# A change to a kernel

A Trainium2 kernel in raw Bass. Each change is traced through the code before it is run; then its result is given, and at the end why.

## The inputs

From the reference program:

~~~python
kernel_name = 'mk_conv_seq_d1_conv_nchw256_r4_8aa79f'
~~~

The reference program's inputs, by name, type and shape:

~~~text
x: float32 [16, 64, 16, 16]
L0_conv_norm1_g: float32 [64]
L0_conv_norm1_b: float32 [64]
L0_conv_in_w: float32 [192, 64]
L0_conv_in_b: float32 [192]
L0_conv_out_w: float32 [64, 64]
L0_conv_out_b: float32 [64]
L0_conv_proj_w: float32 [64, 64]
L0_conv_proj_b: float32 [64]
L0_conv_norm2_g: float32 [64]
L0_conv_norm2_b: float32 [64]
L0_conv_fc1_w: float32 [256, 64]
L0_conv_fc1_b: float32 [256]
L0_conv_fc2_w: float32 [64, 256]
L0_conv_fc2_b: float32 [64]
~~~

## The kernel

This version passes the check below.

~~~python
from contextlib import ExitStack
import numpy as np
import concourse.bass as bass
from concourse import mybir
F32 = mybir.dt.float32
F32R = mybir.dt.float32r
ALU = mybir.AluOpType
ACT = mybir.ActivationFunctionType
AX = mybir.AxisListType
B, C, HH, WW = 16, 64, 16, 16
WIN, SHIFT = 8, 4
HEADS = 8
D = C // HEADS
HIDDEN = 4 * C
EPS = 1e-6
P = 128
TOK = HH * WW
TILES = B // 2
L = WIN * WIN
BLK = TOK // P
GRP = BLK * 2
SLOTS = 4
RG = SLOTS * D
M2 = HIDDEN // P
STEP = 2 * TOK
STEPS = TILES // 2
ALL = TILES * TOK
QB = 4
VB = 5
AHEAD = 3
NV = 10
B1, BQK, QS, BV, OUTB, PROJB, B2, FC2B, FC1B = 0, 1, 2, 3, 4, 5, 6, 7, 8
E_VEC = P
E_SEL = E_VEC + NV
E_SPREAD = E_SEL + 8
E_ONES = E_SPREAD + 16
E_SLOT = E_ONES + 2
E_ROW = E_SLOT + SLOTS
E_G1 = E_ROW + 2
E_IN = E_G1 + 2
EARLY = E_IN + 3 * C
LATE = HIDDEN + M2 * C + 2 * P + C
def swin_block_kernel(nc, x_tok_d, x_ch_d, early_d, late_d, out_d):
    ctx = ExitStack()
    with ctx:
        def sb(name, shape, dtype=F32):
            return ctx.enter_context(nc.sbuf_tensor(name, shape, dtype))
        def bank(name, n=1):
            return ctx.enter_context(nc.psum_tensor(name, [P, n, 512], F32))
        def sem(name):
            return ctx.enter_context(nc.semaphore(name))
        x_tok = sb("x_tok", [P, ALL])
        x_ch = sb("x_ch", [P, ALL])
        early = sb("early", [P, EARLY])
        late = sb("late", [P, LATE])
        ident = early[:, 0:P]
        vec = early[:, E_VEC:E_VEC + NV]
        sel8 = early[:, E_SEL:E_SEL + 8]
        spread16 = early[:, E_SPREAD:E_SPREAD + 16]
        ones2 = early[:, E_ONES:E_ONES + 2]
        slot_mask = early[:, E_SLOT:E_SLOT + SLOTS]
        row_mask = early[:, E_ROW:E_ROW + 2]
        g1 = early[:, E_G1:E_G1 + 1]
        g2 = early[:, E_G1 + 1:E_G1 + 2]
        w_in_t = early[:, E_IN:EARLY]
        w_fc1_t = late[:, 0:HIDDEN]
        w_fc2_t = late[:, HIDDEN:HIDDEN + M2 * C]
        w_v_x = late[0:C, HIDDEN + M2 * C:HIDDEN + M2 * C + P]
        out_w_x = late[0:C, HIDDEN + M2 * C + P:HIDDEN + M2 * C + 2 * P]
        proj_w_t = late[0:C, HIDDEN + M2 * C + 2 * P:LATE]
        mean_w = sb("mean_w", [C, P])
        w_scaled = sb("w_scaled", [P, 3 * C])
        w_qkv = sb("w_qkv", [P, 3 * C])
        b_qk = sb("b_qk", [P, 1])
        b_v = sb("b_v", [P, 1])
        w_out = sb("w_out", [P, 2, C])
        b_out = sb("b_out", [P, 1])
        w_fc1_s = sb("w_fc1_s", [P, HIDDEN])
        w_fc1 = sb("w_fc1", [P, HIDDEN])
        b_fc1 = sb("b_fc1", [P, M2])
        minus_sel = sb("minus_sel", [P, 4, 2, L], F32R)
        zeros = sb("zeros", [P, P])
        stats1 = sb("stats1", [P, 2, GRP, 6])
        mv1 = sb("mv1", [P, 2, GRP, 2])
        var1 = sb("var1", [P, 2, GRP])
        rstd1 = sb("rstd1", [P, 2, GRP])
        minus_half = sb("minus_half", [P, GRP])
        xhat = sb("xhat", [P, 2, TOK])
        xn = sb("xn", [P, 2, TOK])
        qk = sb("qk", [P, QB, 2, TOK])
        masked = sb("masked", [P, QB, SLOTS, 2, TOK])
        vz = sb("vz", [P, VB, 2, BLK, HEADS, 4 * D])
        row_max = sb("row_max", [P, 32])
        max_t = sb("max_t", [P, 32])
        max_x = sb("max_x", [P, 2, 512], F32R)
        probs = sb("probs", [P, 2, 1024])
        sums = sb("sums", [P, 16, 32])
        recip = sb("recip", [P, 16, 2])
        attn_tok = sb("attn_tok", [P, 16, 16])
        attn = sb("attn", [P, TOK])
        y_all = sb("y_all", [P, ALL])
        y_sq = sb("y_sq", [P, TOK])
        y_msq = sb("y_msq", [P, BLK, 2])
        y_var = sb("y_var", [P, BLK, 2])
        rstd2 = sb("rstd2", [P, BLK, 2])
        z_all = sb("z_all", [P, ALL])
        hidden = sb("hidden", [P, 2, M2, 2, STEP])
        result = sb("result", [P, 2, STEP])
        ps_s = bank("ps_s", 2)
        ps_t = bank("ps_t", 2)
        ps_m = bank("ps_m", 2)
        ps_u = bank("ps_u")
        ps_o = bank("ps_o")
        ps_h = [ps_s, ps_m]
        early_loaded = sem("early_loaded")
        late_loaded = sem("late_loaded")
        xch_loaded = sem("xch_loaded")
        zeros_set = sem("zeros_set")
        half_set = sem("half_set")
        mean_w_set = sem("mean_w_set")
        masked_zeroed = [sem(f"masked_zeroed{i}") for i in range(QB)]
        vz_zeroed = sem("vz_zeroed")
        vz_set = sem("vz_set")
        bias_product_done = sem("bias_product_done")
        b_qk_made = sem("b_qk_made")
        w_in_scaled = sem("w_in_scaled")
        w_in_mean_done = sem("w_in_mean_done")
        w_qkv_made = sem("w_qkv_made")
        minus_sel_made = sem("minus_sel_made")
        late_products_done = sem("late_products_done")
        late_weights_made = sem("late_weights_made")
        w_fc1_scaled = sem("w_fc1_scaled")
        w_fc1_mean_done = sem("w_fc1_mean_done")
        w_fc1_made = sem("w_fc1_made")
        x_stats_done = sem("x_stats_done")
        x_moments_done = sem("x_moments_done")
        x_var_done = sem("x_var_done")
        x_rstd_done = sem("x_rstd_done")
        x_scaled = sem("x_scaled")
        x_transposed = sem("x_transposed")
        xn_copied = sem("xn_copied")
        qkv_projected = sem("qkv_projected")
        qk_copied = sem("qk_copied")
        v_copied = sem("v_copied")
        k_masked_first = sem("k_masked_first")
        k_masked = [sem(f"k_masked{i}") for i in range(QB)]
        q_masked = [sem(f"q_masked{i}") for i in range(QB)]
        scores_done = sem("scores_done")
        max_found = sem("max_found")
        max_transposed = sem("max_transposed")
        max_spread = sem("max_spread")
        scores_shifted = sem("scores_shifted")
        probs_done = sem("probs_done")
        values_weighed = sem("values_weighed")
        sums_transposed = sem("sums_transposed")
        recip_done = sem("recip_done")
        attn_scaled = sem("attn_scaled")
        attn_done = sem("attn_done")
        out_projected = sem("out_projected")
        y_done = sem("y_done")
        y_squared = sem("y_squared")
        y_summed = sem("y_summed")
        y_msq_done = sem("y_msq_done")
        y_var_done = sem("y_var_done")
        y_rstd_done = sem("y_rstd_done")
        y_rstd_spread = sem("y_rstd_spread")
        z_done = sem("z_done")
        fc1_done = sem("fc1_done")
        gelu_done = sem("gelu_done")
        fc2_done = sem("fc2_done")
        result_done = sem("result_done")
        xtok_loaded = [sem(f"xtok_loaded{i}") for i in range(4)]
        stored = [sem(f"stored{s}") for s in range(STEPS)]
        XTOK = [(0, 1), (1, 2), (2, 4), (4, 8)]
        def xtok_load(k):
            return next(i for i, (a, b) in enumerate(XTOK) if a <= k < b)
        def tile_ok(k):
            return 0 <= k < TILES
        def tokens(k):
            return slice(k * TOK, (k + 1) * TOK)
        def spread_bank(k):
            return ps_m[:, 1, :] if k < TILES - 2 else ps_u[:, 0, :]
        block = ctx.enter_context(nc.Block())
        @block.sync
        def _(sp):
            def mask_heads(k, dst, src, done):
                b = k % QB
                sp.wait_ge(qk_copied, k + 1)
                if k < QB:
                    sp.wait_ge(masked_zeroed[k], 1)
                else:
                    sp.wait_ge(scores_shifted, 2 * (k - QB) + 2)
                for h in range(SLOTS):
                    sp.dma_start(masked[dst + h:dst + C:SLOTS, b, h], qk[src + h:src + C:SLOTS, b]).then_inc(done, 16)
            for i, (a, b) in enumerate(XTOK[:2]):
                sp.dma_start(x_tok[:, a * TOK:b * TOK], x_tok_d[:, a * TOK:b * TOK]).then_inc(xtok_loaded[i], 16)
            mask_heads(0, C, 0, q_masked[0])
            for k in range(1, TILES):
                mask_heads(k, 0, C, k_masked[k % QB])
                mask_heads(k, C, 0, q_masked[k % QB])
            for s in range(STEPS):
                sp.wait_ge(result_done, s + 1)
                sp.dma_start(out_d[:, s * STEP:(s + 1) * STEP], result[:, s % 2]).then_inc(stored[s], 16)
            for s in range(STEPS):
                sp.wait_ge(stored[s], 16)
        @block.tensor
        def _(pe):
            def warm_up(products):
                for _ in range(products):
                    nc.tensor.matmul(ps_t[:, 0, 0:P], zeros[:], zeros[:], start=True, stop=True)
            def x_transpose(k):
                pe.wait_ge(x_scaled, k + 1)
                if k >= 1:
                    pe.wait_ge(v_copied, 2 * k)
                for n in range(BLK):
                    ins = nc.tensor.transpose(ps_m[:, 0, n * P:(n + 1) * P],
                                              xhat[:, k % 2, n * P:(n + 1) * P], ident)
                ins.then_inc(x_transposed, 1)
            def project_qkv(k):
                pe.wait_ge(xn_copied, k + 1)
                if k >= AHEAD + 3:
                    pe.wait_ge(z_done, k - AHEAD - 2)
                for w in range(2):
                    r = slice(C * w, C * w + C)
                    for s in range(2):
                        nc.tensor.matmul(ps_m[C * s:C * s + C, w, 0:TOK], w_qkv[r, C * s:C * s + C], xn[r, k % 2, :],
                                         start=True, stop=True, tile_position=(C * w, C * s))
                for n in range(BLK):
                    for w in range(2):
                        r = slice(C * w, C * w + C)
                        for u in range(2):
                            t = slice((2 * n + u) * L, (2 * n + u + 1) * L)
                            ins = nc.tensor.matmul(ps_m[C * u:C * u + C, w, TOK + n * C:TOK + (n + 1) * C],
                                                   xn[r, k % 2, t], w_qkv[r, 2 * C:3 * C],
                                                   start=True, stop=True, tile_position=(C * w, C * u))
                ins.then_inc(qkv_projected, 1)
            def score_unit(ps, base, stationary, k, w, n, g, u):
                b = k % QB
                r = base + RG * g
                t = slice((2 * n + u) * L, (2 * n + u + 1) * L)
                return nc.tensor.matmul(ps[L * u:L * u + L, g, n * TOK:(n + 1) * TOK], qk[r:r + RG, b, w, t],
                                        masked[r:r + RG, b, :, w, t], start=(n == 0), stop=True,
                                        skip_group_check=True, tile_position=(r, L * u))
            def scores_ready(k, w):
                if w == 0 and k == 0:
                    pe.wait_ge(k_masked_first, 2)
                elif w == 0:
                    pe.wait_ge(k_masked[k % QB], 64 * (k // QB) + (64 if k % QB else 0))
                if k + w >= 1:
                    pe.wait_ge(max_found, 2 * k + w)
            def scores_t_ready(k, w):
                if w == 0:
                    pe.wait_ge(q_masked[k % QB], 64 * (k // QB) + 64)
                if k + w >= 1:
                    pe.wait_ge(probs_done, 2 * k + w)
            def scores(k, w):
                scores_ready(k, w)
                for n in range(BLK):
                    for g in range(2):
                        for u in range(2):
                            ins = score_unit(ps_s, 0, qk, k, w, n, g, u)
                ins.then_inc(scores_done, 1)
            def scores_both(k, w, j):
                scores_ready(k, w)
                scores_t_ready(j, w)
                for n in range(BLK):
                    for g in range(2):
                        for u in range(2):
                            ins = score_unit(ps_s, 0, qk, k, w, n, g, u)
                    if n == BLK - 1:
                        ins.then_inc(scores_done, 1)
                    for g in range(2):
                        for u in range(2):
                            score_unit(ps_t, C, qk, j, w, n, g, u)
            def scores_t(j, w):
                scores_t_ready(j, w)
                for n in range(BLK):
                    for g in range(2):
                        for u in range(2):
                            score_unit(ps_t, C, qk, j, w, n, g, u)
            def shift_scores(k, w):
                if w == 0:
                    pe.wait_ge(max_spread, k + 1)
                if k + w == 0:
                    pe.wait_ge(minus_sel_made, 1)
                for g in range(2):
                    ins = nc.tensor.matmul(ps_t[:, g, :], minus_sel[:, 2 * w + g].rearrange("q u j -> q (u j)"),
                                           max_x[:, k % 2, :], start=False, stop=True, skip_group_check=True)
                ins.then_inc(scores_shifted, 1)
            def weigh_values(k, w):
                pe.wait_ge(probs_done, 2 * k + w + 1)
                if w == 0:
                    pe.wait_ge(v_copied, 2 * k + 2)
                    if k >= 1:
                        pe.wait_ge(sums_transposed, k)
                    if k == 0:
                        pe.wait_ge(vz_set, 2)
                u5 = ps_u[:].rearrange("q o (w n e g i) -> q (o w) n e g i", w=2, n=BLK, e=2, g=2)
                for g in range(2):
                    for n in range(BLK):
                        for h in range(SLOTS):
                            c = ((g * BLK + n) * SLOTS + h) * L
                            ins = nc.tensor.matmul(u5[32 * h:32 * h + 32, w, n, :, g, :],
                                                   vz[:, k % VB, w, n, SLOTS * g + h, :], probs[:, w, c:c + L],
                                                   start=True, stop=True, tile_position=(0, 32 * h))
                ins.then_inc(values_weighed, 1)
            def project_out(k):
                pe.wait_ge(attn_done, k + 1)
                if k == 0:
                    pe.wait_ge(late_weights_made, 6)
                if k >= 1:
                    pe.wait_ge(y_var_done, k)
                o4 = ps_o[:, 0, 0:TOK].rearrange("q (n u i) -> q n u i", n=BLK, u=2)
                for u in range(2):
                    for j in range(4):
                        w, c = j // 2, 32 * (j % 2)
                        ins = nc.tensor.matmul(o4[32 * j:32 * j + 32, :, u, :], w_out[:, u, c:c + 32],
                                               attn[:, w * P:(w + 1) * P], start=True, stop=True, tile_position=(0, 32 * j))
                ins.then_inc(out_projected, 1)
            def y_sum(k):
                pe.wait_ge(y_done, k + 1)
                pe.wait_ge(y_squared, k + 1)
                for n in range(BLK):
                    for s in range(2):
                        for j in range(4):
                            c = n * P + 32 * j
                            src = y_sq[:, c:c + 32] if s else y_all[:, k * TOK + c:k * TOK + c + 32]
                            ins = nc.tensor.matmul(ps_o[32 * j:32 * j + 32, 0, 4 * n + 2 * s:4 * n + 2 * s + 2], src, ones2,
                                                   start=True, stop=True, tile_position=(0, 32 * j))
                ins.then_inc(y_summed, 1)
            def y_spread(k):
                pe.wait_ge(y_rstd_done, k + 1)
                if k < TILES - 2:
                    pe.wait_ge(v_copied, 2 * min(k + AHEAD + 3, TILES))
                elif k == TILES - 2:
                    pe.wait_ge(sums_transposed, TILES)
                else:
                    pe.wait_ge(z_done, k)
                for n in range(BLK):
                    for j in range(4):
                        ins = nc.tensor.matmul(spread_bank(k)[32 * j:32 * j + 32, n * P:(n + 1) * P],
                                               rstd2[:, n, j // 2:j // 2 + 1].to_broadcast([P, 32]), ident,
                                               start=True, stop=True, tile_position=(0, 32 * j))
                ins.then_inc(y_rstd_spread, 1)
            def fc1(s, m):
                pe.wait_ge(z_done, 2 * s + 2)
                if s == 0:
                    pe.wait_ge(w_fc1_made, 1)
                if s >= 1:
                    pe.wait_ge(gelu_done, 2 * (s - 1) + m + 1)
                for w in range(2):
                    r = slice(C * w, C * w + C)
                    ins = nc.tensor.matmul(ps_h[m][:, w, :], w_fc1[r, m * P:(m + 1) * P],
                                           z_all[r, s * STEP:(s + 1) * STEP],
                                           start=True, stop=True, tile_position=(C * w, 0))
                ins.then_inc(fc1_done, 1)
            def fc2(s):
                pe.wait_ge(gelu_done, 2 * s + 2)
                if s >= 2:
                    pe.wait_ge(result_done, s - 1)
                for m in range(M2):
                    for w in range(2):
                        ins = nc.tensor.matmul(ps_t[C * w:C * w + C, s % 2, :], w_fc2_t[:, m * C:(m + 1) * C],
                                               hidden[:, s % 2, m, w, :], start=(m == 0), stop=(m == M2 - 1),
                                               tile_position=(0, C * w))
                ins.then_inc(fc2_done, 1)
            def late_products():
                pe.wait_ge(late_loaded, 16)
                nc.tensor.matmul(ps_o[:, 0, 0:C], out_w_x, proj_w_t, start=True, stop=True)
                for w in range(2):
                    nc.tensor.matmul(ps_o[C * w:C * w + C, 0, C:C + 1], proj_w_t, vec[0:C, OUTB:OUTB + 1],
                                     start=True, stop=True)
                for m in range(M2):
                    nc.tensor.matmul(ps_o[:, 0, C + 1 + m:C + 2 + m], w_fc1_t[0:C, m * P:(m + 1) * P],
                                     vec[0:C, B2:B2 + 1], start=True, stop=True)
                nc.tensor.matmul(ps_o[:, 0, C + 3:C + 4], w_v_x, vec[0:C, B1:B1 + 1],
                                 start=True, stop=True).then_inc(late_products_done, 1)
            def fc1_mean():
                pe.wait_ge(w_fc1_scaled, 1)
                nc.tensor.matmul(ps_o[:, 0, TOK:2 * TOK], mean_w[:], w_fc1_s[0:C, :],
                                 start=True, stop=True).then_inc(w_fc1_mean_done, 1)
            def bias_of_v():
                pe.wait_ge(late_weights_made, 5)
                for w in range(2):
                    ins = nc.tensor.matmul(ps_o[C * w:C * w + C, 0, C + 4:C + 5], w_out[:, 0, :], b_v[:],
                                           start=True, stop=True)
                ins.then_inc(late_products_done, 1)
            def slot(t):
                more = tile_ok(t + 1)
                if more:
                    scores_both(t + 1, 0, t)
                else:
                    scores_t(t, 0)
                shift_scores(t, 0)
                if tile_ok(t + AHEAD):
                    project_qkv(t + AHEAD)
                if tile_ok(t - 1):
                    weigh_values(t - 1, 1)
                if tile_ok(t - 2):
                    y_sum(t - 2)
                if more:
                    scores_both(t + 1, 1, t)
                else:
                    scores_t(t, 1)
                shift_scores(t, 1)
                if t == 0:
                    fc1_mean()
                    bias_of_v()
                if tile_ok(t + AHEAD + 1):
                    x_transpose(t + AHEAD + 1)
                weigh_values(t, 0)
                if tile_ok(t - 1):
                    project_out(t - 1)
                if tile_ok(t - 2):
                    y_spread(t - 2)
            pe.wait_ge(zeros_set, 1)
            warm_up(8)
            pe.wait_ge(early_loaded, 16)
            nc.tensor.matmul(ps_o[:, 0, 0:1], w_in_t[0:C, 0:2 * C], vec[0:C, B1:B1 + 1],
                             start=True, stop=True).then_inc(bias_product_done, 1)
            warm_up(4)
            pe.wait_ge(mean_w_set, 1)
            pe.wait_ge(w_in_scaled, 1)
            nc.tensor.matmul(ps_u[:, 0, 0:3 * C], mean_w[:], w_scaled[0:C, :],
                             start=True, stop=True).then_inc(w_in_mean_done, 1)
            warm_up(6)
            x_transpose(0)
            warm_up(2)
            pe.wait_ge(w_qkv_made, 1)
            project_qkv(0)
            pe.wait_ge(b_qk_made, 1)
            late_products()
            warm_up(4)
            x_transpose(1)
            warm_up(2)
            project_qkv(1)
            scores(0, 0)
            x_transpose(2)
            scores(0, 1)
            project_qkv(2)
            x_transpose(3)
            for t in range(TILES):
                slot(t)
            weigh_values(TILES - 1, 1)
            y_sum(TILES - 2)
            fc1(0, 0)
            y_spread(TILES - 2)
            project_out(TILES - 1)
            fc1(0, 1)
            fc1(1, 0)
            y_sum(TILES - 1)
            fc2(0)
            fc1(1, 1)
            fc1(2, 0)
            y_spread(TILES - 1)
            fc2(1)
            fc1(2, 1)
            fc1(3, 0)
            fc2(2)
            fc1(3, 1)
            fc2(3)
        @block.vector
        def _(dve):
            def groups(ap):
                return ap.rearrange("q (n c) -> q n c", n=GRP)
            def ln1_stats(k):
                b = k % 2
                dve.wait_ge(xtok_loaded[xtok_load(k)], 16)
                if k >= 2:
                    dve.wait_ge(x_var_done, k - 1)
                for n in range(GRP):
                    c = k * TOK + n * C
                    nc.vector.bn_stats(stats1[:, b, n, :], x_tok[:, c:c + C]).then_inc(x_stats_done, 1)
                dve.wait_ge(x_stats_done, GRP * k + GRP)
                for n in range(GRP):
                    ins = nc.vector.bn_aggr(mv1[:, b, n, :], stats1[:, b, n, :])
                ins.then_inc(x_moments_done, 1)
            def find_max(k, w):
                dve.wait_ge(scores_done, 2 * k + w + 1)
                if k >= 1:
                    dve.wait_ge(max_transposed, k)
                nc.vector.tensor_reduce(row_max[:, 16 * w:16 * w + 16],
                                        ps_s[:].rearrange("q g (h j) -> q (g h) j", j=L),
                                        axis=AX.X, op=ALU.max).then_inc(max_found, 1)
            def transpose_max(k):
                dve.wait_ge(max_found, 2 * k + 2)
                if k >= 1:
                    dve.wait_ge(max_spread, k)
                nc.vector.transpose(max_t[:], row_max[:]).then_inc(max_transposed, 1)
            def normalise(k):
                dve.wait_ge(values_weighed, 2 * k + 2)
                if k >= 1:
                    dve.wait_ge(attn_scaled, k)
                nc.vector.transpose(sums[:].rearrange("q n r -> q (n r)"), ps_u[:, 0, :]).then_inc(sums_transposed, 1)
                dve.wait_ge(sums_transposed, k + 1)
                nc.vector.reciprocal(recip[:], sums[:, :, 2 * D:2 * D + 2]).then_inc(recip_done, 1)
                dve.wait_ge(recip_done, k + 1)
                if k >= 1:
                    dve.wait_ge(attn_done, k)
                nc.vector.tensor_tensor(attn_tok[:].rearrange("q n (u d) -> q n u d", u=2),
                                        sums[:, :, 0:2 * D].rearrange("q n (u d) -> q n u d", u=2),
                                        recip[:].unsqueeze(3).to_broadcast([P, 16, 2, D]),
                                        op=ALU.mult).then_inc(attn_scaled, 1)
                dve.wait_ge(attn_scaled, k + 1)
                if k >= 1:
                    dve.wait_ge(out_projected, k)
                nc.vector.transpose(attn[:], attn_tok[:].rearrange("q n e -> q (n e)")).then_inc(attn_done, 1)
            def residual(k):
                dve.wait_ge(out_projected, k + 1)
                if k == 0:
                    dve.wait_ge(xch_loaded, 16)
                    dve.wait_ge(late_weights_made, 6)
                nc.vector.scalar_tensor_tensor(y_all[:, tokens(k)], ps_o[:, 0, 0:TOK], b_out[:, 0:1], x_ch[:, tokens(k)],
                                               op0=ALU.add, op1=ALU.add).then_inc(y_done, 1)
            def ln2_var(k):
                dve.wait_ge(y_summed, k + 1)
                dve.wait_ge(y_msq_done, k + 1)
                if k >= 1:
                    dve.wait_ge(y_rstd_done, k)
                o = ps_o[:, 0, 0:8].rearrange("q (n s w) -> q n s w", n=BLK, s=2)
                nc.vector.scalar_tensor_tensor(y_var[:], o[:, :, 1, :], EPS, y_msq[:],
                                               op0=ALU.add, op1=ALU.subtract).then_inc(y_var_done, 1)
            def ln2_scale(k):
                dve.wait_ge(y_rstd_spread, k + 1)
                nc.vector.tensor_tensor(z_all[:, tokens(k)], y_all[:, tokens(k)], spread_bank(k)[:, 0:TOK],
                                        op=ALU.mult).then_inc(z_done, 1)
            def mask_k_first():
                dve.wait_ge(qk_copied, 1)
                for h in range(2):
                    ins = nc.vector.tensor_scalar(masked[0:C, 0, h], qk[C:P, 0], slot_mask[C:P, h:h + 1], None, op0=ALU.mult)
                ins.then_inc(k_masked_first, 1)
            def late_weights():
                dve.wait_ge(late_products_done, 1)
                for u in range(2):
                    nc.vector.tensor_scalar(w_out[:, u, :], ps_o[:, 0, 0:C], row_mask[:, u:u + 1], None,
                                            op0=ALU.mult).then_inc(late_weights_made, 1)
                nc.vector.tensor_tensor(b_fc1[:], ps_o[:, 0, C + 1:C + 1 + M2], vec[:, FC1B:FC1B + M2],
                                        op=ALU.add).then_inc(late_weights_made, 1)
                nc.vector.tensor_tensor(b_out[:], ps_o[:, 0, C:C + 1], vec[:, PROJB:PROJB + 1],
                                        op=ALU.add).then_inc(late_weights_made, 1)
                nc.vector.tensor_tensor(b_v[:], ps_o[:, 0, C + 3:C + 4], vec[:, BV:BV + 1],
                                        op=ALU.add).then_inc(late_weights_made, 1)
                nc.vector.tensor_scalar(w_fc1_s[:], w_fc1_t, g2, None, op0=ALU.mult).then_inc(w_fc1_scaled, 1)
            def late_bias():
                dve.wait_ge(late_weights_made, 5)
                dve.wait_ge(late_products_done, 2)
                nc.vector.tensor_tensor(b_out[:], b_out[:], ps_o[:, 0, C + 4:C + 5], op=ALU.add).then_inc(late_weights_made, 1)
                dve.wait_ge(w_fc1_mean_done, 1)
                dve.wait_ge(w_fc1_scaled, 1)
                nc.vector.tensor_tensor(w_fc1[:], w_fc1_s[:], ps_o[:, 0, TOK:2 * TOK],
                                        op=ALU.subtract).then_inc(w_fc1_made, 1)
            def set_ones():
                dve.wait_ge(vz_zeroed, VB)
                v = vz[:].rearrange("q b w n h e -> q (b w n h) e")
                for u in range(2):
                    nc.vector.memset(v[L * u:L * u + L, :, 2 * D + u:2 * D + u + 1], 1.0).then_inc(vz_set, 1)
            def finish(s):
                dve.wait_ge(fc2_done, s + 1)
                dve.wait_ge(y_done, 2 * s + 2)
                if s >= 2:
                    dve.wait_ge(stored[s - 2], 16)
                nc.vector.scalar_tensor_tensor(result[:, s % 2, :], ps_t[:, s % 2, :], vec[:, FC2B:FC2B + 1],
                                               y_all[:, s * STEP:(s + 1) * STEP],
                                               op0=ALU.add, op1=ALU.add).then_inc(result_done, 1)
            def slot(t):
                if tile_ok(t + 1):
                    find_max(t + 1, 0)
                if tile_ok(t + AHEAD + 2):
                    ln1_stats(t + AHEAD + 2)
                if tile_ok(t - 1):
                    normalise(t - 1)
                if tile_ok(t - 2):
                    ln2_var(t - 2)
                if tile_ok(t + 1):
                    find_max(t + 1, 1)
                    transpose_max(t + 1)
                if t == 0:
                    late_bias()
                if tile_ok(t - 1):
                    residual(t - 1)
                if tile_ok(t - 2):
                    ln2_scale(t - 2)
            nc.vector.memset(zeros[:], 0.0).then_inc(zeros_set, 1)
            nc.vector.memset(mean_w[:], 1.0 / C).then_inc(mean_w_set, 1)
            nc.vector.memset(masked[:, 0].rearrange("q h w t -> q (h w t)"), 0.0).then_inc(masked_zeroed[0], 1)
            ln1_stats(0)
            dve.wait_ge(early_loaded, 16)
            nc.vector.tensor_scalar(w_scaled[:, 0:C], w_in_t[:, 0:C], g1, float(D) ** -0.5,
                                    op0=ALU.mult, op1=ALU.mult)
            nc.vector.tensor_scalar(w_scaled[:, C:3 * C], w_in_t[:, C:3 * C], g1, None,
                                    op0=ALU.mult).then_inc(w_in_scaled, 1)
            dve.wait_ge(bias_product_done, 1)
            nc.vector.tensor_scalar(b_qk[:], ps_o[:, 0, 0:1], vec[:, BQK:BQK + 1], vec[:, QS:QS + 1],
                                    op0=ALU.add, op1=ALU.mult).then_inc(b_qk_made, 1)
            dve.wait_ge(w_in_mean_done, 1)
            dve.wait_ge(w_in_scaled, 1)
            nc.vector.tensor_tensor(w_qkv[:], w_scaled[:], ps_u[:, 0, 0:3 * C], op=ALU.subtract).then_inc(w_qkv_made, 1)
            ln1_stats(1)
            ln1_stats(2)
            mask_k_first()
            late_weights()
            find_max(0, 0)
            ln1_stats(3)
            find_max(0, 1)
            transpose_max(0)
            nc.vector.memset(masked[:, 3].rearrange("q h w t -> q (h w t)"), 0.0).then_inc(masked_zeroed[3], 1)
            set_ones()
            ln1_stats(4)
            for t in range(TILES):
                slot(t)
            ln2_var(TILES - 2)
            normalise(TILES - 1)
            ln2_scale(TILES - 2)
            residual(TILES - 1)
            ln2_var(TILES - 1)
            finish(0)
            ln2_scale(TILES - 1)
            finish(1)
            finish(2)
            finish(3)
        @block.scalar
        def _(act):
            def copy_xn(k):
                act.wait_ge(x_transposed, k + 1)
                if k >= 2:
                    act.wait_ge(qkv_projected, k - 1)
                nc.scalar.activation(xn[:, k % 2, :], ps_m[:, 0, 0:TOK], ACT.Copy).then_inc(xn_copied, 1)
            def copy_qk(k):
                act.wait_ge(qkv_projected, k + 1)
                if k == 0:
                    act.wait_ge(b_qk_made, 1)
                if k >= QB:
                    act.wait_ge(scores_shifted, 2 * (k - QB) + 2)
                nc.scalar.activation(qk[:, k % QB], ps_m[:, :, 0:TOK], ACT.Identity,
                                     bias=b_qk[:, 0:1]).then_inc(qk_copied, 1)
            def copy_v(k):
                if k < VB:
                    act.wait_ge(vz_zeroed, k + 1)
                if k >= VB:
                    act.wait_ge(values_weighed, 2 * (k - VB) + 2)
                for u in range(2):
                    r = slice(L * u, L * u + L)
                    nc.scalar.activation(
                        vz[r, k % VB, :, :, :, D * u:D * u + D].rearrange("q w n h d -> q w (n h) d"),
                        ps_m[r, :, TOK:TOK + P].rearrange("q w (m d) -> q w m d", d=D),
                        ACT.Copy).then_inc(v_copied, 1)
            def exponentiate(k, w):
                act.wait_ge(scores_shifted, 2 * k + w + 1)
                if k >= 1:
                    act.wait_ge(values_weighed, 2 * (k - 1) + w + 1)
                nc.scalar.activation(probs[:, w, :], ps_t[:].rearrange("q g c -> q (g c)"), ACT.Exp).then_inc(probs_done, 1)
            def square_y(k):
                act.wait_ge(y_done, k + 1)
                if k >= 1:
                    act.wait_ge(y_summed, k)
                nc.scalar.activation(y_sq[:], y_all[:, tokens(k)], ACT.Square).then_inc(y_squared, 1)
            def mask_k_first():
                act.wait_ge(qk_copied, 1)
                act.wait_ge(masked_zeroed[0], 1)
                for h in range(2, SLOTS):
                    ins = nc.scalar.activation(masked[0:C, 0, h], qk[C:P, 0], ACT.Copy, scale=slot_mask[C:P, h:h + 1])
                ins.then_inc(k_masked_first, 1)
            def square_mean(k):
                act.wait_ge(y_summed, k + 1)
                if k >= 1:
                    act.wait_ge(y_var_done, k)
                nc.scalar.activation(y_msq[:], ps_o[:, 0, 0:8].rearrange("q (n s w) -> q n s w", n=BLK, s=2)[:, :, 0, :],
                                     ACT.Square).then_inc(y_msq_done, 1)
            def gelu(s, m):
                act.wait_ge(fc1_done, 2 * s + m + 1)
                if s == 0 and m == 0:
                    act.wait_ge(late_weights_made, 3)
                if s >= 2:
                    act.wait_ge(fc2_done, s - 1)
                nc.scalar.activation(hidden[:, s % 2, m], ps_h[m][:], ACT.Gelu,
                                     bias=b_fc1[:, m:m + 1]).then_inc(gelu_done, 1)
            def slot(t):
                exponentiate(t, 0)
                if tile_ok(t + AHEAD):
                    copy_qk(t + AHEAD)
                    copy_v(t + AHEAD)
                if tile_ok(t - 2):
                    square_mean(t - 2)
                exponentiate(t, 1)
                if tile_ok(t + AHEAD + 1):
                    copy_xn(t + AHEAD + 1)
                if tile_ok(t - 1):
                    square_y(t - 1)
            act.dma_start(early[:], early_d).then_inc(early_loaded, 16)
            for i, (a, b) in enumerate(XTOK[2:], 2):
                act.dma_start(x_tok[:, a * TOK:b * TOK], x_tok_d[:, a * TOK:b * TOK]).then_inc(xtok_loaded[i], 16)
                if i == 2:
                    act.dma_start(late[:], late_d).then_inc(late_loaded, 16)
            act.dma_start(x_ch[:], x_ch_d).then_inc(xch_loaded, 16)
            act.wait_ge(early_loaded, 16)
            nc.scalar.activation(minus_sel[:].rearrange("q a u j -> q (a u) j"), sel8.unsqueeze(2).to_broadcast([P, 8, L]),
                                 ACT.Copy).then_inc(minus_sel_made, 1)
            copy_xn(0)
            copy_qk(0)
            mask_k_first()
            copy_v(0)
            copy_xn(1)
            copy_qk(1)
            copy_v(1)
            copy_xn(2)
            copy_qk(2)
            copy_v(2)
            copy_xn(3)
            for t in range(TILES):
                slot(t)
            square_mean(TILES - 2)
            gelu(0, 0)
            square_y(TILES - 1)
            gelu(0, 1)
            square_mean(TILES - 1)
            for s in range(1, STEPS):
                for m in range(M2):
                    gelu(s, m)
        @block.gpsimd
        def _(pool):
            def groups(ap):
                return ap.rearrange("q (n c) -> q n c", n=GRP)
            def ln1_rstd(k):
                b = k % 2
                pool.wait_ge(x_moments_done, k + 1)
                nc.gpsimd.tensor_scalar(var1[:, b, :], mv1[:, b, :, 1], 1.0, EPS,
                                        op0=ALU.mult, op1=ALU.add).then_inc(x_var_done, 1)
                pool.wait_ge(x_var_done, k + 1)
                nc.gpsimd.tensor_tensor(rstd1[:, b, :], var1[:, b, :], minus_half[:], op=ALU.pow).then_inc(x_rstd_done, 1)
            def ln1_scale(k):
                b = k % 2
                pool.wait_ge(x_rstd_done, k + 1)
                if k >= 2:
                    pool.wait_ge(x_transposed, k - 1)
                nc.gpsimd.tensor_tensor(groups(xhat[:, b, :]), groups(x_tok[:, tokens(k)]),
                                        rstd1[:, b, :].unsqueeze(2).to_broadcast([P, GRP, C]),
                                        op=ALU.mult).then_inc(x_scaled, 1)
            def spread_max(k):
                pool.wait_ge(max_transposed, k + 1)
                if k >= 2:
                    pool.wait_ge(scores_shifted, 2 * (k - 2) + 2)
                nc.gpsimd.tensor_tensor(max_x[:, k % 2, :].rearrange("q (n i) -> q n i", n=16),
                                        max_t[:].unsqueeze(1).to_broadcast([P, 16, 32]),
                                        spread16.unsqueeze(2).to_broadcast([P, 16, 32]),
                                        op=ALU.mult).then_inc(max_spread, 1)
            def ln2_rstd(k):
                pool.wait_ge(y_var_done, k + 1)
                if k >= 1:
                    pool.wait_ge(y_rstd_spread, k)
                nc.gpsimd.tensor_tensor(rstd2[:].rearrange("q n w -> q (n w)"), y_var[:].rearrange("q n w -> q (n w)"),
                                        minus_half[:], op=ALU.pow).then_inc(y_rstd_done, 1)
            def zero_values(b):
                nc.gpsimd.memset(vz[:, b].rearrange("q w n h e -> q (w n h e)"), 0.0).then_inc(vz_zeroed, 1)
            def slot(t):
                if tile_ok(t + AHEAD + 2):
                    ln1_rstd(t + AHEAD + 2)
                    ln1_scale(t + AHEAD + 2)
                if tile_ok(t - 2):
                    ln2_rstd(t - 2)
                if tile_ok(t + 1):
                    spread_max(t + 1)
            def zero_masked(b):
                nc.gpsimd.memset(masked[:, b].rearrange("q h w t -> q (h w t)"), 0.0).then_inc(masked_zeroed[b], 1)
            nc.gpsimd.memset(minus_half[:], -0.5).then_inc(half_set, 1)
            zero_masked(1)
            pool.wait_ge(half_set, 1)
            ln1_rstd(0)
            ln1_scale(0)
            zero_values(0)
            ln1_rstd(1)
            ln1_scale(1)
            ln1_rstd(2)
            ln1_scale(2)
            zero_values(1)
            zero_masked(2)
            ln1_rstd(3)
            ln1_scale(3)
            pool.wait_ge(early_loaded, 16)
            for b in range(2, VB):
                zero_values(b)
            spread_max(0)
            ln1_rstd(4)
            ln1_scale(4)
            for t in range(TILES):
                slot(t)
            ln2_rstd(TILES - 2)
            ln2_rstd(TILES - 1)
def kernel(**inputs):
    import concourse.bacc as bacc
    from concourse.bass_utils import run_bass_kernel_spmd
    a = {k.replace("L0_conv_", ""): np.asarray(v) for k, v in inputs.items()}
    f = a["x"].dtype
    xr = np.roll(a["x"], (-SHIFT, -SHIFT), (2, 3)).reshape(2, TILES, C, HH // WIN, WIN, WW // WIN, WIN)
    x_ch = xr.transpose(0, 2, 1, 3, 5, 4, 6).reshape(P, ALL)
    x_tok = xr.transpose(5, 4, 6, 1, 3, 0, 2).reshape(P, ALL)
    q = np.arange(P)
    ident = np.eye(P, dtype=f)
    row_ch = (q // D // 2 % 2 * SLOTS + q // 32) * D + q % D
    qk_ch = (q % C // 32 * SLOTS + q % SLOTS) * D + q % 32 // SLOTS
    slot_mask = np.zeros((P, SLOTS), f)
    slot_mask[q, q % SLOTS] = 1
    in_w = np.concatenate([a["in_w"][qk_ch[:C]], a["in_w"][C + qk_ch[:C]], a["in_w"][2 * C:]], 0)
    sel8 = np.zeros((P, 4, 2), f)
    sel8[q, q % 32 // 8, q // L] = -1
    spread16 = np.zeros((P, 8, 2), f)
    spread16[q, q % 8, q // 32 % 2] = 1
    ones2 = np.zeros((P, 2), f)
    ones2[q, q // C] = 1.0 / C
    row_mask = np.zeros((P, 2), f)
    row_mask[q, q // D % 2] = 1
    def twice(v):
        return np.concatenate([v, v], 0)
    in_b = a["in_b"]
    q_scale = np.where(q < C, float(D) ** -0.5, 1.0).astype(f)
    vecs = np.stack([twice(a["norm1_b"]), np.concatenate([in_b[:C][qk_ch[:C]], in_b[C:2 * C][qk_ch[:C]]]), q_scale, in_b[2 * C:][row_ch],
                     twice(a["out_b"]), twice(a["proj_b"]), twice(a["norm2_b"]),
                     twice(a["fc2_b"]), a["fc1_b"][:P], a["fc1_b"][P:]], 1)
    early = np.concatenate([ident, vecs, sel8.reshape(P, 8), spread16.reshape(P, 16), ones2, slot_mask, row_mask,
                            twice(a["norm1_g"])[:, None], twice(a["norm2_g"])[:, None], twice(in_w.T)], 1)
    late = np.concatenate([twice(a["fc1_w"].T),
                           a["fc2_w"].T.reshape(M2, P, C).transpose(1, 0, 2).reshape(P, M2 * C),
                           twice(a["in_w"][2 * C:].T[:, row_ch]), twice(a["out_w"][:, row_ch]),
                           twice(a["proj_w"].T)], 1)
    nc = bacc.Bacc("TRN2", target_bir_lowering=False, num_devices=1)
    arrays, args = {}, []
    for name, v in (("x_tok_d", x_tok), ("x_ch_d", x_ch), ("early_d", early), ("late_d", late)):
        arrays[name] = np.ascontiguousarray(v)
        args.append(nc.dram_tensor(name, v.shape, mybir.dt.from_np(v.dtype), kind="ExternalInput").ap())
    args.append(nc.dram_tensor("out_d", (P, ALL), F32, kind="ExternalOutput").ap())
    swin_block_kernel(nc, *args)
    r = run_bass_kernel_spmd(nc, [arrays], core_ids=[0])
    out = np.asarray(r.results[0]["out_d"]).reshape(2, C, TILES, HH // WIN, WW // WIN, WIN, WIN)
    out = out.transpose(0, 2, 1, 3, 5, 4, 6).reshape(B, C, HH, WW)
    return np.roll(out, (SHIFT, SHIFT), (2, 3))
~~~

## The check

Each version is built for the chip and then run in the instruction-level simulator with its race detector on. The run must end, and the outputs must be finite and agree with the reference within bounds. A version can fail by a data race, a semaphore race, a deadlock, NaN or inf, wrong values, a read of memory that it has not written, or a refusal by the build. The simulator fills memory that was never written with NaN and refuses most reads of bytes that still belong to an earlier tile.

## Change 1, to the kernel above

~~~diff
--- before.py
+++ after.py
@@ -100,6 +100,7 @@
         attn = sb("attn", [P, TOK])
         y_all = sb("y_all", [P, ALL])
         y_sq = sb("y_sq", [P, TOK])
+        y_mean = sb("y_mean", [P, BLK, 2])
         y_msq = sb("y_msq", [P, BLK, 2])
         y_var = sb("y_var", [P, BLK, 2])
         rstd2 = sb("rstd2", [P, BLK, 2])
@@ -111,7 +112,6 @@
         ps_m = bank("ps_m", 2)
         ps_u = bank("ps_u")
         ps_o = bank("ps_o")
-        ps_h = [ps_s, ps_m]
         early_loaded = sem("early_loaded")
         late_loaded = sem("late_loaded")
         xch_loaded = sem("xch_loaded")
@@ -160,6 +160,7 @@
         y_done = sem("y_done")
         y_squared = sem("y_squared")
         y_summed = sem("y_summed")
+        y_mean_done = sem("y_mean_done")
         y_msq_done = sem("y_msq_done")
         y_var_done = sem("y_var_done")
         y_rstd_done = sem("y_rstd_done")
@@ -178,8 +179,16 @@
             return 0 <= k < TILES
         def tokens(k):
             return slice(k * TOK, (k + 1) * TOK)
+        def store_parts(s):
+            return [(0, STEP // 2), (STEP // 2, STEP)] if s == STEPS - 1 else [(0, STEP)]
         def spread_bank(k):
-            return ps_m[:, 1, :] if k < TILES - 2 else ps_u[:, 0, :]
+            if k < TILES - 3:
+                return ps_m[:, 1, :]
+            return (ps_s, ps_u, ps_o)[k - TILES + 3][:, 0, :]
+        def fc1_bank(s, m):
+            return (ps_m, ps_t, ps_s)[(2 * s + m) % 3]
+        def fc2_bank(s, a=0):
+            return ps_o if s == 2 else ps_s if a else ps_u
         block = ctx.enter_context(nc.Block())
         @block.sync
         def _(sp):
@@ -199,10 +208,11 @@
                 mask_heads(k, 0, C, k_masked[k % QB])
                 mask_heads(k, C, 0, q_masked[k % QB])
             for s in range(STEPS):
-                sp.wait_ge(result_done, s + 1)
-                sp.dma_start(out_d[:, s * STEP:(s + 1) * STEP], result[:, s % 2]).then_inc(stored[s], 16)
+                for i, (a, b) in enumerate(store_parts(s)):
+                    sp.wait_ge(result_done, s + 1 + i)
+                    sp.dma_start(out_d[:, s * STEP + a:s * STEP + b], result[:, s % 2, a:b]).then_inc(stored[s], 16)
             for s in range(STEPS):
-                sp.wait_ge(stored[s], 16)
+                sp.wait_ge(stored[s], 16 * len(store_parts(s)))
         @block.tensor
         def _(pe):
             def warm_up(products):
@@ -330,12 +340,12 @@
                 ins.then_inc(y_summed, 1)
             def y_spread(k):
                 pe.wait_ge(y_rstd_done, k + 1)
-                if k < TILES - 2:
+                if k < TILES - 3:
                     pe.wait_ge(v_copied, 2 * min(k + AHEAD + 3, TILES))
                 elif k == TILES - 2:
                     pe.wait_ge(sums_transposed, TILES)
-                else:
-                    pe.wait_ge(z_done, k)
+                elif k == TILES - 1:
+                    pe.wait_ge(y_var_done, TILES)
                 for n in range(BLK):
                     for j in range(4):
                         ins = nc.tensor.matmul(spread_bank(k)[32 * j:32 * j + 32, n * P:(n + 1) * P],
@@ -343,27 +353,35 @@
                                                start=True, stop=True, tile_position=(0, 32 * j))
                 ins.then_inc(y_rstd_spread, 1)
             def fc1(s, m):
-                pe.wait_ge(z_done, 2 * s + 2)
-                if s == 0:
+                i = 2 * s + m
+                pe.wait_ge(z_done, max(2 * s + 2, {0: TILES - 3, 2: TILES - 2}.get(i, 0)))
+                if i == 0:
                     pe.wait_ge(w_fc1_made, 1)
-                if s >= 1:
-                    pe.wait_ge(gelu_done, 2 * (s - 1) + m + 1)
+                if i == 1:
+                    pe.wait_ge(probs_done, 2 * TILES)
+                if i >= 3:
+                    pe.wait_ge(gelu_done, i - 2)
                 for w in range(2):
                     r = slice(C * w, C * w + C)
-                    ins = nc.tensor.matmul(ps_h[m][:, w, :], w_fc1[r, m * P:(m + 1) * P],
+                    ins = nc.tensor.matmul(fc1_bank(s, m)[:, w, :], w_fc1[r, m * P:(m + 1) * P],
                                            z_all[r, s * STEP:(s + 1) * STEP],
                                            start=True, stop=True, tile_position=(C * w, 0))
                 ins.then_inc(fc1_done, 1)
             def fc2(s):
                 pe.wait_ge(gelu_done, 2 * s + 2)
-                if s >= 2:
-                    pe.wait_ge(result_done, s - 1)
-                for m in range(M2):
-                    for w in range(2):
-                        ins = nc.tensor.matmul(ps_t[C * w:C * w + C, s % 2, :], w_fc2_t[:, m * C:(m + 1) * C],
-                                               hidden[:, s % 2, m, w, :], start=(m == 0), stop=(m == M2 - 1),
-                                               tile_position=(0, C * w))
-                ins.then_inc(fc2_done, 1)
+                if s == 0:
+                    pe.wait_ge(z_done, TILES - 1)
+                if s == 1:
+                    pe.wait_ge(result_done, 1)
+                if s == STEPS - 1:
+                    pe.wait_ge(result_done, 2)
+                for a, b in store_parts(s):
+                    for m in range(M2):
+                        for w in range(2):
+                            ins = nc.tensor.matmul(fc2_bank(s, a)[C * w:C * w + C, 0, a:b], w_fc2_t[:, m * C:(m + 1) * C],
+                                                   hidden[:, s % 2, m, w, a:b], start=(m == 0), stop=(m == M2 - 1),
+                                                   tile_position=(0, C * w), skip_group_check=True)
+                    ins.then_inc(fc2_done, 1)
             def late_products():
                 pe.wait_ge(late_loaded, 16)
                 nc.tensor.matmul(ps_o[:, 0, 0:C], out_w_x, proj_w_t, start=True, stop=True)
@@ -409,6 +427,9 @@
                 if tile_ok(t + AHEAD + 1):
                     x_transpose(t + AHEAD + 1)
                 weigh_values(t, 0)
+                if not more:
+                    fc1(0, 0)
+                    weigh_values(t, 1)
                 if tile_ok(t - 1):
                     project_out(t - 1)
                 if tile_ok(t - 2):
@@ -441,23 +462,21 @@
             x_transpose(3)
             for t in range(TILES):
                 slot(t)
-            weigh_values(TILES - 1, 1)
+            fc1(0, 1)
             y_sum(TILES - 2)
-            fc1(0, 0)
+            fc1(1, 0)
+            project_out(TILES - 1)
+            fc1(1, 1)
             y_spread(TILES - 2)
-            project_out(TILES - 1)
-            fc1(0, 1)
-            fc1(1, 0)
             y_sum(TILES - 1)
             fc2(0)
-            fc1(1, 1)
+            y_spread(TILES - 1)
             fc1(2, 0)
-            y_spread(TILES - 1)
+            fc1(2, 1)
             fc2(1)
-            fc1(2, 1)
             fc1(3, 0)
+            fc1(3, 1)
             fc2(2)
-            fc1(3, 1)
             fc2(3)
         @block.vector
         def _(dve):
@@ -513,11 +532,16 @@
                 nc.vector.scalar_tensor_tensor(y_all[:, tokens(k)], ps_o[:, 0, 0:TOK], b_out[:, 0:1], x_ch[:, tokens(k)],
                                                op0=ALU.add, op1=ALU.add).then_inc(y_done, 1)
             def ln2_var(k):
+                o = ps_o[:, 0, 0:8].rearrange("q (n s w) -> q n s w", n=BLK, s=2)
                 dve.wait_ge(y_summed, k + 1)
+                if k >= TILES - 2:
+                    dve.wait_ge(y_var_done, k)
+                    nc.vector.tensor_copy(y_mean[:], o[:, :, 0, :]).then_inc(y_mean_done, 1)
+                    dve.wait_ge(y_mean_done, k - TILES + 3)
+                    nc.vector.tensor_tensor(y_msq[:], y_mean[:], y_mean[:], op=ALU.mult).then_inc(y_msq_done, 1)
                 dve.wait_ge(y_msq_done, k + 1)
                 if k >= 1:
                     dve.wait_ge(y_rstd_done, k)
-                o = ps_o[:, 0, 0:8].rearrange("q (n s w) -> q n s w", n=BLK, s=2)
                 nc.vector.scalar_tensor_tensor(y_var[:], o[:, :, 1, :], EPS, y_msq[:],
                                                op0=ALU.add, op1=ALU.subtract).then_inc(y_var_done, 1)
             def ln2_scale(k):
@@ -555,13 +579,14 @@
                 for u in range(2):
                     nc.vector.memset(v[L * u:L * u + L, :, 2 * D + u:2 * D + u + 1], 1.0).then_inc(vz_set, 1)
             def finish(s):
-                dve.wait_ge(fc2_done, s + 1)
                 dve.wait_ge(y_done, 2 * s + 2)
                 if s >= 2:
                     dve.wait_ge(stored[s - 2], 16)
-                nc.vector.scalar_tensor_tensor(result[:, s % 2, :], ps_t[:, s % 2, :], vec[:, FC2B:FC2B + 1],
-                                               y_all[:, s * STEP:(s + 1) * STEP],
-                                               op0=ALU.add, op1=ALU.add).then_inc(result_done, 1)
+                for i, (a, b) in enumerate(store_parts(s)):
+                    dve.wait_ge(fc2_done, s + 1 + i)
+                    nc.vector.scalar_tensor_tensor(result[:, s % 2, a:b], fc2_bank(s, a)[:, 0, a:b], vec[:, FC2B:FC2B + 1],
+                                                   y_all[:, s * STEP + a:s * STEP + b],
+                                                   op0=ALU.add, op1=ALU.add).then_inc(result_done, 1)
             def slot(t):
                 if tile_ok(t + 1):
                     find_max(t + 1, 0)
@@ -608,10 +633,10 @@
             ln1_stats(4)
             for t in range(TILES):
                 slot(t)
+            normalise(TILES - 1)
             ln2_var(TILES - 2)
-            normalise(TILES - 1)
+            residual(TILES - 1)
             ln2_scale(TILES - 2)
-            residual(TILES - 1)
             ln2_var(TILES - 1)
             finish(0)
             ln2_scale(TILES - 1)
@@ -672,7 +697,7 @@
                     act.wait_ge(late_weights_made, 3)
                 if s >= 2:
                     act.wait_ge(fc2_done, s - 1)
-                nc.scalar.activation(hidden[:, s % 2, m], ps_h[m][:], ACT.Gelu,
+                nc.scalar.activation(hidden[:, s % 2, m], fc1_bank(s, m)[:], ACT.Gelu,
                                      bias=b_fc1[:, m:m + 1]).then_inc(gelu_done, 1)
             def slot(t):
                 exponentiate(t, 0)
@@ -684,7 +709,7 @@
                 exponentiate(t, 1)
                 if tile_ok(t + AHEAD + 1):
                     copy_xn(t + AHEAD + 1)
-                if tile_ok(t - 1):
+                if tile_ok(t - 1) and tile_ok(t + 1):
                     square_y(t - 1)
             act.dma_start(early[:], early_d).then_inc(early_loaded, 16)
             for i, (a, b) in enumerate(XTOK[2:], 2):
@@ -708,12 +733,13 @@
             copy_xn(3)
             for t in range(TILES):
                 slot(t)
-            square_mean(TILES - 2)
             gelu(0, 0)
+            square_y(TILES - 2)
+            gelu(0, 1)
+            gelu(1, 0)
             square_y(TILES - 1)
-            gelu(0, 1)
-            square_mean(TILES - 1)
-            for s in range(1, STEPS):
+            gelu(1, 1)
+            for s in range(2, STEPS):
                 for m in range(M2):
                     gelu(s, m)
         @block.gpsimd
~~~

### Trace

1. Hunks in order.
   - `y_mean` [P,2,2] is added to SBUF, `ps_h` is dropped, and semaphore `y_mean_done` is added.
   - `store_parts` splits step 3 into (0,256) and (256,512).
   - `spread_bank` gives ps_m bank 1 for k<5, then ps_s, ps_u, ps_o for k=5, 6, 7.
   - `fc1_bank` rotates ps_m, ps_t, ps_s. `fc2_bank` gives ps_u for s=0, 1, ps_o for s=2, and ps_u then ps_s for s=3.
   - sync: stores go per part, and the final wait is 32 for s=3.
   - PE: the waits of `y_spread`, `fc1` and `fc2` change; `fc1(0,0)` and `weigh_values(7,1)` move into slot 7; the tail is reordered.
   - DVE: `ln2_var` for k=6, 7 makes its own square; `finish` goes by parts; the tail is reordered.
   - ACT: `gelu` uses the new banks, `square_y(6)` moves to the tail, and `square_mean(6)` and `square_mean(7)` go.

2. Space and operands. `y_mean` adds 16 bytes per partition. The large tensors (masked 32 KiB, vz 20, hidden 16, six of 8 KiB, and the rest) total about 148,400 bytes, far below the limit of about 208 KiB. PSUM stays at 2+2+2+1+1 = 8 banks. `tensor_copy(y_mean, o[:, :, 0, :])` has shape [P,2,2] on both sides and one PSUM input; the product that follows is all SBUF. No `ps_h` use remains: `fc1` and `gelu` both call `fc1_bank`.

3. `fc1(0,0)` writes ps_m. It waits for `z_done` 5, so `ln2_scale(4)` has read the last spread in ps_m bank 1. Could ACT still be reading the projections? `y_spread(4)`, earlier on PE, waits for `v_copied` 2*min(10,8)=16. ACT is strict FIFO, with `copy_qk(7)` ahead of both halves of `copy_v(7)`. Could `z_done` 5 need later PE work? `ln2_scale(4)` sits in DVE slot 6 and needs `project_out(5)` and `y_spread(4)`, both in PE slot 6. No cycle.

4. `weigh_values(7,1)` waits for `probs_done` 16. `exponentiate(7,1)` needs `scores_shifted` 16 and `values_weighed` 14, the latter from `weigh_values(6,1)` earlier in the slot. ACT reaches it without `square_y(6)`, which now comes later. `project_out(6)` needs `attn_done` 7 and `y_var_done` 6, which slot 7 of DVE supplies from `y_sum(5)` and `square_mean(5)`.

5. `y_spread(5)` writes ps_s bank 0 with only `y_rstd_done` 6 as its own wait. Is `find_max(7,1)` finished? `shift_scores(7,0)` waited for `max_spread` 8; Pool's `spread_max(7)` waited for `max_transposed` 8; DVE's `transpose_max(7)` waited for `max_found` 16. That chain orders the read before the write.

6. `fc1(0,1)` writes ps_t after `probs_done` 16, so the last exponential has read it. `fc1(1,0)` has i=2, bank ps_s, and waits for `z_done` max(4,6)=6: `ln2_scale(5)`, the only reader of the spread there, is complete. PE issued `y_spread(5)` earlier, so this can be met.

7. `y_sum(6)` needs `y_done` 7 and `y_squared` 7. ACT's order is `gelu(0,0)`, which needs `fc1_done` 1, then `square_y(6)`, which needs `y_summed` 6. PE issued both producers earlier. `residual(6)` has read ps_o by `y_done` 7.

8. `ln2_var(6)`: could its y_msq write collide with ACT's last one? It waits for `y_var_done` 6, whose producer waited for `y_msq_done` 6. ACT makes exactly six increments, from slots 2 to 7; DVE makes 7 and 8. DVE passed the wait for 6 before issuing increment 7, so no different increment can meet the wait for 7. `y_mean_done` is waited at 6-8+3=1, then at 2. For k=7, `y_var_done` 7 shows that the earlier product and subtraction have finished. The y_var rewrite has `y_rstd_done` k.

9. `project_out(7)` writes ps_o after `y_var_done` 7, which covers both the mean copy and the variance read; no ACT read remains. DVE gets there through `normalise(7)`, needing `values_weighed` 16 and `out_projected` 7, both already issued. `fc1(1,1)` has i=3, bank ps_m, and `gelu_done` 1 retires `gelu(0,0)`.

10. `y_spread(6)` writes ps_u after `sums_transposed` 8. DVE then does `residual(7)` and `ln2_scale(6)`. `y_sum(7)` needs `square_y(7)`, behind `gelu(0,1)` and `gelu(1,0)` with `fc1_done` 2 and 3, both issued. `fc2(0)` writes ps_u after `z_done` 7, so the spread has been read; DVE reaches that before `ln2_var(7)`.

11. `y_spread(7)` writes ps_o after `y_var_done` 8. Pool's `ln2_rstd(7)` needs `y_rstd_spread` 7, already issued. DVE does `ln2_var(7)`, `finish(0)` on `fc2_done` 1, then `ln2_scale(7)`. PE issued `fc2(0)` before `y_spread(7)`, which agrees with that order.

12. Remaining fc1 trips:
   - i=4 uses ps_t after `gelu_done` 2
   - i=5 uses ps_s after 3
   - i=6 uses ps_m after 4, with `z_done` 8
   - i=7 uses ps_t after 5

   Each count retires the gelu three trips earlier. The two w products of a trip use different row tiles and different banks. For hidden, `gelu(2,*)` waits for `fc2_done` 1 and `gelu(3,*)` for 2.

13. fc2: s=1 reuses ps_u after `result_done` 1. s=2 writes ps_o with no explicit wait for its reader; does `ln2_scale(7)` still read it? `fc1(3,0)`, earlier on PE, waited for `z_done` 8. s=3 writes ps_u after `result_done` 2, and ps_s columns 256:512 after `gelu_done` 8, which includes `gelu(2,1)`. Each part starts its own group with m=0. The w halves lie in different quadrants, so one `start` does not clear the other's bits.

14. Counts: fc2 increments to 1, 2, 3, then 4 and 5. `finish(3)` waits for 4 and 5 and reads the matching banks, so DVE reads ps_u while PE may write ps_s. `result_done` reaches 5; sync waits for 4, then 5. Two DMAs share `stored[3]`, whose only wait is for the full 32. `result` slots 0 and 1 are reused after `stored[0]` and `stored[1]` reach 16.

15. Weighing: no race, cycle, stale bank or bad operand was found. The riskiest new access is `y_spread(5)` into ps_s without a wait of its own; it is closed by `pe.wait_ge(max_spread, k + 1)` through Pool and DVE. The similar write of `fc2(2)` into ps_o is closed by the `z_done` 8 wait of `fc1(3,0)`. The forecast is that the version passes.

Verdict before the run: it passes the check (chance of passing: 94 in 100).

### Result

The version passed the check. It also gave the right result on a Trainium2 chip.

## Why change 1 passed

A near version failed with a data race:

~~~text
PsumBankConflict: PSUM bank conflict (core 0): DVE READ(ps_u) and the earlier PE WRITE(ps_u) both use PSUM bank 6, partitions 0-31, and nothing orders them: the earlier instruction is PE instruction #984 and engine DVE is only synchronized with PE instructions through #981.
Prior Instruction I-1333 :  PE Matmult out=[dt.float32@ps_u_set+256:[[512, 64], [1, 256]]] in=[dt.float32@hidden_set+3328:[[4096, 128], [1, 256]], dt.float32@late_set+320:[[704, 128], [1, 64]]] start_tensor_calc=False stop_tensor_calc=True tile_size=(128, 64) tile_position=(0, 0) 
[cut]
~~~

From that version to this one:

~~~diff
--- before.py
+++ after.py
@@ -188,6 +188,6 @@
         def fc1_bank(s, m):
             return (ps_m, ps_t, ps_s)[(2 * s + m) % 3]
-        def fc2_bank(s):
-            return ps_o if s == 2 else ps_u
+        def fc2_bank(s, a=0):
+            return ps_o if s == 2 else ps_s if a else ps_u
         block = ctx.enter_context(nc.Block())
         @block.sync
@@ -379,5 +379,5 @@
                     for m in range(M2):
                         for w in range(2):
-                            ins = nc.tensor.matmul(fc2_bank(s)[C * w:C * w + C, 0, a:b], w_fc2_t[:, m * C:(m + 1) * C],
+                            ins = nc.tensor.matmul(fc2_bank(s, a)[C * w:C * w + C, 0, a:b], w_fc2_t[:, m * C:(m + 1) * C],
                                                    hidden[:, s % 2, m, w, a:b], start=(m == 0), stop=(m == M2 - 1),
                                                    tile_position=(0, C * w), skip_group_check=True)
@@ -585,5 +585,5 @@
                 for i, (a, b) in enumerate(store_parts(s)):
                     dve.wait_ge(fc2_done, s + 1 + i)
-                    nc.vector.scalar_tensor_tensor(result[:, s % 2, a:b], fc2_bank(s)[:, 0, a:b], vec[:, FC2B:FC2B + 1],
+                    nc.vector.scalar_tensor_tensor(result[:, s % 2, a:b], fc2_bank(s, a)[:, 0, a:b], vec[:, FC2B:FC2B + 1],
                                                    y_all[:, s * STEP + a:s * STEP + b],
                                                    op0=ALU.add, op1=ALU.add).then_inc(result_done, 1)
~~~

The easiest place to break is the split last step. `store_parts(3)` gives (0, 256) and (256, 512). After the first part, `fc2_done` reaches 4 and DVE may read it while PE is still issuing the second part. The columns are disjoint, but bank conflicts are judged by bank and partitions, as the message says; the Trainium skill's PSUM page states the same rule by bank and 32-partition quadrant, even for disjoint columns.

`return ps_o if s == 2 else ps_s if a else ps_u` sends the second part to ps_s, so the open pair uses two banks.

The near version used ps_u for both parts. Its message fits this: the write starts at ps_u+256 with 256 columns. `hidden` offset 3328 is 2048 + 1024 + 256 (slot 1, m=1, w=0, a=256), and `late` offset 320 is 256 + 64. PE #984 is therefore the third of the four second-part products, and #981 the last of the first part. The DVE read is likely the first part of `finish(3)`, released by `dve.wait_ge(fc2_done, s + 1 + i)` at 4.

The new home is free: `fc2(3)` waits for `gelu_done` 8, which covers `gelu(2,1)`, the last reader of ps_s. `finish` selects its bank with the same `fc2_bank(s, a)`.

The trace in hindsight. The forecast was right. Steps 13 and 14 decided it: step 13 freed ps_s through `gelu_done` 8, and step 14 stated that "DVE reads ps_u while PE may write ps_s". That is the pair that failed in the near version. Step 15 named `y_spread(5)` as the riskiest access instead; its chain through `max_spread` 8 and `max_found` 16 recounts correctly. The pass is consistent with the shared `y_msq_done` in step 8 (six ACT increments, then 7 and 8 from DVE) and with the moved tail order in steps 7 to 11. No step rested on left-out lines.

To carry over. When one output is split into column parts so that an engine can read the first while PE writes the next, check that parts open together lie in different PSUM banks; disjoint columns of one bank on the same partitions still conflict. Then check who last read the added bank.
